# A change to a kernel

A Trainium2 kernel in raw Bass. Each change is traced through the code before it is run; then its result is given, and at the end why.

## The inputs

The reference program's inputs, by name, type and shape:

~~~text
L0_attn_hidden_states: float32 [1, 2048, 512]
L0_attn_w_in: float32 [1284, 512]
L0_attn_conv_w: float32 [768, 4]
L0_attn_conv_b: float32 [768]
L0_attn_A_log: float32 [4]
L0_attn_D: float32 [4]
L0_attn_dt_bias: float32 [4]
L0_attn_w_out: float32 [512, 512]
L0_attn_ln1_w: float32 [512]
L0_attn_ln2_w: float32 [512]
L0_attn_gate_w: float32 [1792, 512]
L0_attn_up_w: float32 [1792, 512]
L0_attn_down_w: float32 [512, 1792]
L0_ffn_qweight: int32 [512, 512]
L0_ffn_scales: float32 [512, 8]
L0_ffn_zeros: float32 [512, 8]
L0_ffn_lora_A: float32 [16, 512]
L0_ffn_lora_B: float32 [512, 16]
L0_ffn_bias: float32 [512]
~~~

## The kernel

This version passes the check below. Parts that the changes do not touch are left out, as marked.

~~~python
import itertools
from contextlib import ExitStack
import concourse.bass as bass
from concourse import mybir
ALU = mybir.AluOpType
ACT = mybir.ActivationFunctionType
F32 = mybir.dt.float32
F16 = mybir.dt.float16
BF16 = mybir.dt.bfloat16
I32 = mybir.dt.int32
AX_X = mybir.AxisListType.X
P = 128
# ... lines 13 to 23 left out
def build(nc, x_in, w_in_t, conv_w, conv_b, a_log, d_skip, dt_bias, w_out_t, ln1_w, ln2_w,
          gate_t, up_t, down_t, q_t, scales_t, zeros_t, lora_a, lora_b_t, bias, out):
    T, DM = x_in.shape
    KB = DM // P
# ... lines 28 to 34 left out
    INTER = gate_t.shape[1]
    RANK = lora_a.shape[0]
    ST = 512
    NS = T // ST
    CH = ST // P
    NCH = T // P
    PAIR = 2 * P
    NP = INTER // PAIR
    NC = 4
    assert ZB == H == KB == 4 and CB == 2 + H and NTAP == 4 and INTER % PAIR == 0
    LORA_SCALE = 1.0 / RANK
    ctx = ExitStack()
    with ctx:
        def sb(name, shape, dt=F32):
            return ctx.enter_context(nc.sbuf_tensor(name, shape, dt))
        def sem(name):
            return ctx.enter_context(nc.semaphore(name))
# ... lines 52 to 54 left out
        raw_gu = sb("raw_gu", [P, 2, KB, PAIR])
# ... lines 56 to 78 left out
        n1 = sb("n1", [P, DM])
# ... lines 80 to 103 left out
        s34 = stage[:, 4096:5120].rearrange("p (s k n) -> p s k n", s=2, k=2)
        s_tmp += [s34[:, n, :, :] for n in range(2)]
        def strassen_home(g, u, s_):
            return (g.rearrange("p (a k n) -> p a k n", a=2, k=KB), u.rearrange("p (a k n) -> p a k n", a=2, k=2),
                    s_.rearrange("p (a s k n) -> p a s k n", a=2, s=4, k=2))
        w_st = [strassen_home(n1[:, :].bitcast(F16), d_diag[:, :, :].rearrange("p h q -> p (h q)").bitcast(F16)[:, 0:512],
# ... lines 110 to 124 left out
        dw = raw_gu[:, :, :, :].rearrange("p g k n -> p (g k n)")[:, 0:NPC * NTAP * P].rearrange("p (b t q) -> p b t q", b=NPC, t=NTAP)
# ... lines 126 to 128 left out
        cT_all = raw_gu[:, :, :, :].rearrange("p g k n -> p (g k n)").bitcast(F16)
# ... lines 130 to 149 left out
        mx = sb("mx", [P, 2])
# ... lines 151 to 161 left out
        mxa3 = sb("mxa3", [P, 3])
        pw3 = sb("pw3", [P, 3])
# ... lines 164 to 168 left out
        sw3 = sb("sw3", [P, 3])
# ... lines 170 to 190 left out
        PS = ctx.enter_context(nc.psum_tensor("PS", [P, 8, 512], F32))
        B_P = (0, 1, 2)
        B_TA, B_TB, B_G, B_CS, B_YT, B_SS = range(2, 8)
        W_IN_PIECES = (slice(DI, DI + 2 * P), slice(DI + 2 * P, NPROJ), slice(0, DI))
        W_BANKS = ((4, 5), (6, 7))
        B_MAX = 6
        MAX_AT = (0, 2 * P)
        SLOTS = ((0, 1, 2), (3, 4), (5, 6, 7), (8, 9))
# ... lines 199 to 208 left out
        def bank(b):
            return PS[:, b, :]
        def heads(b):
            return PS[:, b, :].rearrange("p (h q) -> p h q", h=H)
# ... lines 213 to 225 left out
        e_max = sem("e_max"); e_maxT = sem("e_maxT"); e_max1 = sem("e_max1"); e_all = sem("e_all"); e_wsum = sem("e_wsum"); e_scale = sem("e_scale"); e_whi = sem("e_whi"); e_wlo = sem("e_wlo"); e_small = sem("e_small"); e_fhi = sem("e_fhi"); e_flo = sem("e_flo")
# ... lines 227 to 244 left out
        e_h2T, e_ncs, e_gu, e_tanh_g, e_silu_g, e_gated, e_gated_hi = (
            sem(n) for n in "e_h2T e_ncs e_gu e_tanh_g e_silu_g e_gated e_gated_hi".split())
        e_T, e_thi, e_tlo, e_norm, e_sadd, e_add, e_dn, e_ev, e_p1, = (
            sem(n) for n in "e_T e_thi e_tlo e_norm e_sadd e_add e_dn e_ev e_p1 ".split())
        e_gated_lo, e_down, e_acc, e_w_gu0, e_w_gu1d, e_w_hi, e_fold, e_mk = (
            sem(n) for n in "e_gated_lo e_down e_acc e_w_gu0 e_w_gu1d e_w_hi e_fold e_mk".split())
        e_scx, e_wscale, e_dsx, e_descale, e_c_var, e_c_rstd, e_c_scale = (
# ... lines 252 to 257 stand in the diff
        def put(key, done, b=None):
            b = next(turn) if b is None else b
            PLAN[key] = b, freed[b]
            freed[b] = done
        def put_proj(i, q):
            put(("proj", i, q), (e_conv, i * CB + q + 1) if q < CB else (e_sz, i * ZB + q - CB + 1))
        for q in range(NPL):
            put_proj(0, q)
            if q in (3, 5):
                c = NF + (q - 3) // 2
                put(("f", c), (e_x1, c + 1))
        for c in range(NCH):
            i, j = divmod(c, CH)
# ... lines 271 to 277 stand in the diff
                put(("gu", j, 0), (e_gated, j + 1), B_P[0])
                put(("gu", j, 1), (e_gated, j + 1), B_P[1])
            put(("w", c), (e_x2, c + 1), None if i + 1 < NS else B_P[2])
            if i + 1 < NS:
                for q in SLOTS[j][1:]:
                    put_proj(i + 1, q)
        PLAN["mx", 1] = B_SS, (e_state, NCH)
        def gu_bank(p, n, g):
            return PLAN["gu", n, g][0] if p == 0 and n < EARLY_GU else 2 * (n % 2) + g
        NU = (NP - 1) * 4
        UNITS = [(p, x, u) for p in range(1, NP)
# ... lines 289 to 292 left out
        DOWNS = [(0, c) for c in range(2 * CH, NCH)] + [(p, c) for p in range(1, NP - 1) for c in range(NCH)]
# ... lines 294 to 309 left out
        def downs_of(m):
            n = (4, 2, 1, 1)[m] if m < 4 else 4
            first = (0, 4, 6, 7)[m] if m < 4 else 8 + 4 * (m - 4)
            return list(range(first, first + n))
# ... lines 314 to 338 left out
        def _(sp_):
# ... lines 340 to 367 left out
            def load_pair(p):
                cols = bass.ds(p * PAIR, PAIR)
                if p > 1:
                    sp_.wait_ge(e_w_gu1d, p * 2 - 1)
                sp_.dma_start(raw_gu[:, 0, :, :], gate_v[:, :, cols]).then_inc(s_raw, 16)
                sp_.dma_start(raw_gu[:, 1, :, :], up_v[:, :, cols]).then_inc(s_raw, 16)
                if p > 1:
                    sp_.wait_ge(e_w_gu1d, p * 2)
                sp_.dma_start(raw_d[:, :, :], down_t[cols, :].rearrange("(b p) n -> p b n", p=P)).then_inc(s_raw, 16)
# ... lines 377 to 409 left out
            for c in range(NCH):
# ... lines 411 to 413 left out
                if c == 3 * CH + 1:
                    sp_.wait_ge(e_w_gu1d, 2)
# ... lines 416 to 422 left out
            for p in range(2, NP):
# ... lines 424 to 439 left out
        def _(po):
            n_self = [0]
            def chain(ins):
                n_self[0] += 1
                ins.then_inc(e_pool, 1)
# ... lines 445 to 464 left out
            def scan_c(c, j):
                cols = slice(j * P, (j + 1) * P)
# ... lines 467 to 469 left out
                po.tensor_tensor(xbc[s][:, 2:CB, cols], xbc[s][:, 2:CB, cols], ecs[:, j % 2, :, :], ALU.mult).then_inc(e_Cdec, 1)
# ... lines 471 to 565 left out
            def t_op(q, n):
# ... lines 567 to 580 left out
                elif n == 2:
                    po.tensor_tensor(t1, t3, t1, ALU.subtract).then_inc(e_T, 1)
# ... lines 583 to 585 left out
                elif n == 4:
                    po.wait_ge(e_T, 4 * q + 1)
                    po.tensor_tensor(t3, t2_, t3, ALU.subtract).then_inc(e_T, 1)
                elif n == 5:
                    po.wait_ge(e_T, 4 * q + 2)
                    po.tensor_tensor(t2_, t2_, t1, ALU.subtract).then_inc(e_T, 1)
# ... lines 592 to 594 left out
                else:
                    po.wait_ge(e_T, 4 * q + 3)
                    po.tensor_tensor(t4, t2_, t4, ALU.subtract).then_inc(e_T, 1)
            def s_adds(p):
                base = (p - 1) * 4
                a11, a12, a21, a22 = (raw_gu[:, g, k:k + 2, :] for g in range(2) for k in (0, 2))
# ... lines 601 to 605 left out
                po.tensor_tensor(s_tmp[2], a11, a21, ALU.subtract).then_inc(e_sadd, 1)
                po.wait_ge(e_sadd, base + 1)
                po.tensor_tensor(s_tmp[1], s_tmp[0], a11, ALU.subtract).then_inc(e_sadd, 1)
                po.wait_ge(e_sadd, base + 3)
                po.tensor_tensor(s_tmp[3], a12, s_tmp[1], ALU.subtract).then_inc(e_sadd, 1)
# ... lines 611 to 627 left out
            def unit(m):
# ... lines 629 to 632 left out
                if p + 1 < NP and n == 2:
# ... lines 634 to 658 left out
        def _(ac):
            def hi0(c, j):
                ac.wait_ge(e_x_scale, c + 1)
                if 0 < c <= NF:
                    ac.wait_ge(e_n0_tr, c)
                if c == NF:
                    ac.wait_ge(s_h1[1], 16)
                elif c > NF:
                    ac.wait_ge(s_n0T, (c - NF) * 16)
                for dst in ((n0[:, :],) if c < NF else (n0[:, :], n0_p[:, 0, :])):
                    last = ac.activation(dst, x_t[:, j, :], ACT.Identity, scale=r0[:, c:c + 1], bias=b0[:, c:c + 1])
                last.then_inc(e_n0_hi, 1)
            def tc0(c):
# ... lines 672 to 674 left out
                ac.activation(nT32[c % 2].rearrange("p k t -> p (k t)"), bank(B_TA), ACT.Copy).then_inc(e_n0T, 1)
# ... lines 676 to 688 left out
            def hi2(c, j):
# ... lines 690 to 692 left out
                ac.activation(h2n_p[:, 0, :], x2[:, j % 2, :], ACT.Copy, scale=r2[:, c:c + 1]).then_inc(e_h2_hi, 1)
# ... lines 694 to 700 left out
            def scan1(c, j):
                s = j % 2
                ac.wait_ge(e_xB_tr, c + 1)
                if c - 1 > 0:
                    ac.wait_ge(e_dstate, c - 1)
                ac.activation(tm[:, s, :, :], PS[:, B_TB, 0:2 * P].rearrange("p (a t) -> p a t", a=2), ACT.Copy).then_inc(e_xB_T, 1)
# ... lines 707 to 722 left out
            def scan2(c, j):
                s = j % 2
                ac.wait_ge(e_wv, c + 1)
                for h in range(H):
                    last = ac.activation(xds[:, s, h, :], tm[:, s, 0, :], ACT.Copy, scale=wv[:, s, h:h + 1])
                last.then_inc(e_xds, 1)
            def hi_gu(x):
                for g in range(2):
                    last = ac.activation(w_gu[0][:, g, :, x * P:(x + 1) * P], raw_gu[:, g, :, x * P:(x + 1) * P], ACT.Copy, scale=sw3[:, g:g + 1])
                return last
            def cut_a():
                ac.wait_ge(e_wscale, 1)
                hi_gu(0).then_inc(e_w_hi, 1)
# ... lines 736 to 742 left out
            def build_dw(b):
                for k in range(NTAP):
                    last = ac.activation(dw[:, b, k, :], ident[:, :], ACT.Copy, scale=cw[:, b, k:k + 1])
                last.then_inc(e_dw, 1)
            def conv_pre(b):
# ... lines 748 to 750 left out
                ac.activation(pre[:, w, 0:NTAP - 1], hist[:, b, :], ACT.Copy)
                ac.activation(pre[:, w, NTAP - 1:], bank(PLAN["proj", 0, b][0]), ACT.Copy).then_inc(e_conv, 1)
                ac.wait_ge(e_conv, b + 1)
                ac.activation(hist[:, b, :], pre[:, w, ST:], ACT.Copy).then_inc(e_hist, 1)
# ... lines 755 to 760 left out
            def conv(i, b):
# ... lines 762 to 767 left out
                ac.activation(pre[:, w, 0:NTAP - 1], hist[:, b, :], ACT.Copy)
                ac.activation(pre[:, w, NTAP - 1:], src, ACT.Copy)
# ... lines 770 to 772 left out
                ac.activation(hist[:, b, :], pre[:, w, ST:], ACT.Copy).then_inc(e_hist, 1)
# ... lines 774 to 778 left out
            def tanh_z(i, h):
                if i * ZB + h > 0:
                    ac.wait_ge(e_sz, i * ZB + h)
                ac.wait_ge(e_proj, i * NPL + CB + h + 1)
                ac.activation(th[:, 1, :], bank(PLAN["proj", i, CB + h][0]), ACT.Tanh, scale=d_ih[:, :]).then_inc(e_tanh_z, 1)
# ... lines 784 to 786 left out
            def slot_a(i, q):
                if q < CB:
                    conv(i, q)
                else:
                    tanh_z(i, q - CB)
# ... lines 792 to 794 left out
            def w_in_hi(piece):
                for k in range(KB):
                    last = ac.activation(w_in[0][:, k, piece], raw_in[:, k, piece], ACT.Copy, scale=lsw[:, k:k + 1])
                last.then_inc(e_whi, 1)
            def fold(g):
                if g == 0:
                    ac.wait_ge(s_raw, 48)
                for k in range(KB):
                    last = ac.activation(raw_gu[:, g, k, :], raw_gu[:, g, k, :], ACT.Copy, scale=ln2[:, k:k + 1])
                last.then_inc(e_fold, 1)
            def step(c):
                i, j = divmod(c, CH)
                a = c + 2 * CH
                if c > 0:
                    i_late, late = (c - 1) // CH + 1, SLOTS[(c - 1) % CH][1:]
                if c + 1 < NCH:
                    scan_ecs(c + 1, (c + 1) % CH)
                    scan1(c + 1, (c + 1) % CH)
                if c > 0 and i_late < NS:
                    for q in late[1:]:
                        slot_a(i_late, q)
                    slot_b(i_late, late[0])
                if a + 1 < NCH:
                    hi0(a + 1, (a + 1) % CH)
                if c > 0 and i_late < NS:
                    for q in late[1:]:
                        slot_b(i_late, q)
                if c > 0:
# ... lines 823 to 828 stand in the diff
                    scan2(c + 1, (c + 1) % CH)
                if c == 3 * CH:
                    t_his(0, 0, 1, 2, 3)
                renorm(c)
# ... lines 833 to 839 stand in the diff
                else:
                    gate_a(0, j)
                    gate_b(0, j)
                square(c, j)
                if i + 1 < NS:
                    slot_a(i + 1, SLOTS[j][1])
                if c in (2 * CH - 2, 2 * CH - 1):
# ... lines 847 to 851 left out
            def prologue():
                conv_pre(0)
                hi1(4, 0)
                for k in range(KB):
                    ac.activation(w_ffn[0][:, k, :], wf[:, k, :], ACT.Copy, scale=sw[:, 0:1]).then_inc(e_fhi, 1)
                conv_pre(1)
                hi0(6, 2)
# ... lines 859 to 863 left out
                hi1(5, 1)
                conv_post(1)
                hi0(7, 3)
                conv(0, 3)
                conv_post(2)
                conv(0, 4)
                tanh(0, 3)
# ... lines 871 to 885 stand in the diff
                ac.wait_ge(s_win[k], 16)
                ac.activation(stage[:, :].bitcast(BF16)[:, k * NPROJ:(k + 1) * NPROJ], raw_in[:, k, :], ACT.Abs, accum_out=mxk[:, k:k + 1]).then_inc(e_wsum, 1)
            ac.dma_start(zt[0:NG, :], zeros_t).then_inc(s_la, 16)
            ac.wait_ge(e_szero, 1)
            ac.dma_start(sel_rows[R_LORA:R_LORA + RANK, :], lora_a).then_inc(s_la, 16)
            ac.dma_start(al[:, :], a_log.broadcast_to([P, H])).then_inc(s_head, 16)
            ac.dma_start(ln1[:, :], ln1_w).then_inc(s_head, 16)
            ac.dma_start(cw[:, :, :], conv_w.rearrange("p (b t) -> p b t", b=CB)).then_inc(s_head, 16)
            hi0(0, 0)
            tc0(0)
            hi0(1, 1)
# ... lines 897 to 901 left out
            hi0(2, 2)
# ... lines 903 to 906 left out
            hi0(3, 3)
# ... lines 908 to 912 left out
            hi0(4, 0)
# ... lines 914 to 917 left out
            hi0(5, 1)
# ... lines 919 to 922 left out
            def dn_hi(p):
                ac.activation(w_dn[p % 2][:, 0, :, :], raw_d[:, :, :], ACT.Copy, scale=sw3[:, 2:3]).then_inc(e_w_hi, 1)
# ... lines 925 to 927 left out
            def norm(p, part):
                if part == 0:
                    ac.wait_ge(e_wscale, p + 1)
                for n in ((0, 1, 2), (3, 4, 5), (6, 7))[part]:
                    src = raw_gu[:, n // KB, n % KB, :]
                    last = ac.activation(src, src, ACT.Copy, scale=lsw3[:, n:n + 1])
                if part == 2:
                    last.then_inc(e_norm, 1)
            def hi_st(p, x, part):
                cols = slice(x * P, (x + 1) * P)
# ... lines 938 to 944 stand in the diff
                    ac.activation(s_[:, 0, 0, :, :], s_tmp[0][:, :, cols], ACT.Copy)
                    return ac.activation(s_[:, 0, 1, :, :], s_tmp[1][:, :, cols], ACT.Copy)
                return ac.activation(s_[:, 0, 2:4, :, :], s34[:, :, :, cols], ACT.Copy)
            def st_a(p, part):
                if part == 0:
                    if p > 1:
                        ac.wait_ge(e_gu, 2 * NS + 7 * (last_unit(p - 1, 0) + 1))
                    else:
                        ac.wait_ge(e_wo, NCH)
                last = hi_st(p, 0, part)
                if part == 2:
                    last.then_inc(e_w_hi, 1)
            def st_b(p, part):
# ... lines 958 to 963 left out
                if part == 2:
                    last.then_inc(e_w_hi, 1)
# ... lines 966 to 968 left out
            def t_hi(q, r_):
# ... lines 970 to 975 left out
                ac.activation(t_home(q, 0, r_), t_sum(q, r_), ACT.Copy).then_inc(e_thi, 1)
# ... lines 977 to 987 left out
            def hi_s(m, ab):
# ... lines 989 to 997 left out
                ac.activation(m_of(p, x)[:, 0, i, :], (c22 if ab else u3)[m % 2], ACT.Copy).then_inc(e_gated_hi, 1)
            def copy_p1(m):
# ... lines 1000 to 1004 left out
                ac.activation(p1s, p_bank(m, IP1), ACT.Copy).then_inc(e_p1, 1)
            def evict(d):
# ... lines 1007 to 1013 left out
                ac.activation(d_tmps[d % 3], bank(d_bank(d)), ACT.Copy, scale=d_d[:, p % 3:p % 3 + 1]).then_inc(e_ev, 1)
# ... lines 1015 to 1021 left out
            def gate_b(p, n):
                k = order_of(p)[n]
                ac.wait_ge(e_gated, n + 1)
                ac.activation(m_of(p, k // NS)[:, 0, k % NS, :], gp[:, n % 2, :], ACT.Copy).then_inc(e_gated_hi, 1)
# ... lines 1026 to 1035 left out
            for part in range(3):
                st_a(1, part)
# ... lines 1038 to 1044 left out
            def weight_work(p, n, part):
                if n == 0 and p > 1:
                    st_b(p, part)
                elif p + 1 < NP:
                    if n == 2:
                        norm(p + 1, part)
                    if n == 3:
                        st_a(p + 1, part)
# ... lines 1053 to 1102 left out
        def _(ve):
            n_self = [0]
            def chain(ins):
                n_self[0] += 1
                ins.then_inc(e_dve, 1)
                ve.wait_ge(e_dve, n_self[0])
            def link(ins, s, count):
                ins.then_inc(s, 1)
                ve.wait_ge(s, count)
# ... lines 1112 to 1119 left out
            def power_of_two(pw_, sw_, top, link_):
                link_(ve.tensor_scalar(top, top, TINY, None, ALU.max))
                link_(ve.tensor_scalar(pw_.bitcast(I32), top.bitcast(I32), 0x7F800000, None, ALU.bitwise_and))
                link_(ve.tensor_scalar(sw_.bitcast(I32), pw_.bitcast(I32), 0x7F800000, None, ALU.bitwise_xor))
                link_(ve.tensor_scalar(sw_, sw_, 2.0 ** (W_TOP - 1), None, ALU.mult))
            def stats(src, mv, stat, e_link, base, e_ve):
                link(ve.bn_stats(stat, src), e_link, base + 1)
                link(ve.bn_aggr(mv[:, 0:2], stat), e_link, base + 2)
# ... lines 1128 to 1132 left out
            def prep0(c, j):
                ve.wait_ge(s_x[j], (c * 1 + (CH - j)) * (16 // CH))
                stats(x_t[:, j, :], mv0[:, c, :], st6[:, 0, :], e_x_bn, c * 2, e_x_var)
# ... lines 1136 to 1139 left out
            def ffn_weight(k):
                s_, z = W_BANKS[k % 2]
                ve.wait_ge(s_q[k], 16)
                ve.wait_ge(e_parts, k + 1)
                chain(ve.scalar_tensor_tensor(wf[:, k, :], bank(s_), LORA_SCALE, q_raw[:, k, :], ALU.mult, ALU.mult))
                ve.scalar_tensor_tensor(wf[:, k, :], bank(z), LORA_SCALE, wf[:, k, :], ALU.mult, ALU.add).then_inc(e_wf, 1)
            def ffn_max():
# ... lines 1147 to 1149 left out
                ve.tensor_reduce(mx[:, 0:1], mxf[:, :], AX_X, ALU.max).then_inc(e_max, 1)
            def max_row(n):
                ve.wait_ge(e_maxT, n + 1)
                ve.tensor_reduce(mx1[:, n:n + 1], PS[0:1, B_MAX, MAX_AT[n]:MAX_AT[n] + P], AX_X, ALU.max).then_inc(e_max1, 1)
            def max_all(n):
                ve.wait_ge(e_all, n + 1)
                chain(ve.tensor_copy(mxa[:, n:n + 1], PS[:, B_MAX, MAX_AT[n] + P:MAX_AT[n] + P + 1]))
            def ffn_scale():
                max_all(0)
                power_of_two(pw[:, 0:1], sw[:, 0:1], mxa[:, 0:1], chain)
                ve.sem_inc(e_scale, 1)
                chain(ve.tensor_scalar(d_f[:, :], pw[:, 0:1], 0.5 * 2.0 ** -W_TOP / ACT_SCALE, None, ALU.mult))
            def ffn_lo():
                for k in range(KB):
                    ve.wait_ge(e_fhi, k + 1)
                    ve.scalar_tensor_tensor(w_ffn[1][:, k, :], wf[:, k, :], sw[:, 0:1], w_ffn[0][:, k, :],
                                            ALU.mult, ALU.subtract).then_inc(e_flo, 1)
            def w_in_bound():
# ... lines 1168 to 1170 left out
                ve.tensor_reduce(mx[:, 1:2], mxk[:, :], AX_X, ALU.max, apply_absolute_value=True).then_inc(e_max, 1)
            def w_in_scale():
                max_all(1)
                power_of_two(pw[:, 1:2], sw[:, 1:2], mxa[:, 1:2], chain)
# ... lines 1175 to 1187 left out
            def w_in_lo(n):
                ve.wait_ge(e_whi, n + 1)
                piece = W_IN_PIECES[n]
                for k in range(KB):
                    last = ve.scalar_tensor_tensor(w_in[1][:, k, piece], raw_in[:, k, piece], lsw[:, k:k + 1], w_in[0][:, k, piece],
                                                   ALU.mult, ALU.subtract)
                last.then_inc(e_wlo, 1)
            def lo(pair_, src):
                return ve.tensor_tensor(pair_[:, 1, :], src, pair_[:, 0, :], ALU.subtract)
            def lo0(c, j):
                ve.wait_ge(e_n0_hi, c + 1)
                lo(n0_p, n0[:, :]).then_inc(e_n0_lo, 1)
# ... lines 1200 to 1202 left out
            def lo2(c):
                ve.wait_ge(e_h2_hi, c + 1)
                ve.scalar_tensor_tensor(h2n_p[:, 1, :], x2[:, c % 2, :], r2[:, c:c + 1], h2n_p[:, 0, :],
                                        ALU.mult, ALU.subtract).then_inc(e_h2_lo, 1)
            def x1_stats(c, j, b):
                ve.wait_ge(e_ffn, c + 1)
                ve.wait_ge(*biased(c))
                link(ve.scalar_tensor_tensor(chunk_of(xs, c), bank(b), 0.5 / ACT_SCALE if c < NF else d_f[:, :], x_t[:, j, :], ALU.mult, ALU.add),
                     e_x1, c + 1)
                stats(chunk_of(xs, c), mv1[:, c, :], st6[:, 1, :], e_x1_bn, c * 2, e_x1_var)
            def cut_decay(i, k):
                base = i * 3
                rows = PS[:, B_TB, ROW_AT:ROW_AT + P]
                if k == 0:
                    ve.wait_ge(e_cs_col, i + 1)
                    ve.tensor_copy(cs_b[0:K_CS, :], rows[0:K_CS]).then_inc(e_cs_cut, 1)
                    ve.tensor_scalar(ncs[:, i % 2, :], PS[:, B_TB, COL_AT:COL_AT + NT], -1.0, None, ALU.mult).then_inc(e_ncs, 1)
                elif k == 1:
                    ve.wait_ge(e_cs_cut, base + 1)
                    ve.tensor_tensor(cs_r[0:3 * NT, :], rows[0:3 * NT], cs_b[0:3 * NT, :], ALU.subtract).then_inc(e_cs_cut, 1)
# ... lines 1223 to 1225 left out
                else:
                    ve.wait_ge(e_cs_cut, base + 3)
                    ve.tensor_tensor(cs_b[0:NT, :], cs_r[0:NT, :], cs_b[0:NT, :], ALU.subtract).then_inc(e_cs_b, 1)
# ... lines 1229 to 1232 left out
            def scan1(c, j):
                s = j % 2
                ve.wait_ge(e_G, c + 1)
                ve.wait_ge(e_Ld, c + 1)
                if c - 1 > 0:
                    ve.wait_ge(e_Y, c - 1)
                for h in range(H):
                    last = ve.scalar_tensor_tensor(S[:, s, h, :], heads(B_G)[:, h, :], dt[:, (c // CH) % 2, j * H + h:j * H + h + 1], Ld[:, h, :],
                                                   ALU.mult, ALU.mult)
                last.then_inc(e_S, 1)
            def gate_y(c, j):
                cols = slice(j * P, (j + 1) * P)
# ... lines 1245 to 1247 left out
                y = szs[(c // CH) % 2][:, :, cols]
                ve.scalar_tensor_tensor(y, heads(B_YT), d_ih[:, :], y, ALU.mult, ALU.mult).then_inc(e_y, 1)
            def advance(c, j):
# ... lines 1251 to 1253 left out
                for h in range(H):
                    last = ve.scalar_tensor_tensor(state[:, h, :], state[:, h, :], ecs[:, s, h, P - 1:P], heads(B_SS)[:, h, :],
# ... lines 1256 to 1263 left out
            def taps(i, b, beside=None):
# ... lines 1265 to 1267 left out
                for k in range(NTAP - 1):
                    if k > 0:
                        ve.wait_ge(e_tapx, base + k)
                    ins = ve.scalar_tensor_tensor(xbc[i % 2][:, b, :], pre[:, w, k:k + ST], cw[:, b, k:k + 1], xbc[i % 2][:, b, :],
                                                  ALU.mult, ALU.add)
                    ins.then_inc(e_tapx if k < NTAP - 2 else e_taps, 1)
# ... lines 1274 to 1278 left out
            def silu_z(i, h):
                ve.wait_ge(e_tanh_z, i * ZB + (h + 1))
                ve.scalar_tensor_tensor(szs[i % 2][:, h, :], th[:, 1, :], 1.0, bank(PLAN["proj", i, CB + h][0]), ALU.add, ALU.mult).then_inc(e_sz, 1)
            def maximum_gu(g):
                ve.wait_ge(e_fold, g + 1)
                return ve.tensor_reduce(mx3[:, g:g + 1], raw_gu[:, g, :, :], mybir.AxisListType.XY, ALU.max, apply_absolute_value=True)
# ... lines 1285 to 1287 left out
            def bound_g(p, g):
                if g == 0:
                    ve.wait_ge(s_raw, (p + 1) * 48)
                ve.tensor_reduce(mk[:, g * KB:(g + 1) * KB], raw_gu[:, g, :, :], AX_X, ALU.max, apply_absolute_value=True).then_inc(e_mk, 1)
            def bounds(p):
                rows = mk[:, 0:2 * KB].rearrange("p (g k) -> p g k", g=2)
                ve.tensor_reduce(mx3[:, 2:3], raw_d[:, :, :], mybir.AxisListType.XY, ALU.max, apply_absolute_value=True)
                ve.wait_ge(e_mk, p * 2)
                chain(ve.tensor_tensor(rows, rows, ln2[:, :].unsqueeze(1).broadcast_to([P, 2, KB]), ALU.mult))
                ve.tensor_reduce(mx3[:, 0:2], rows, AX_X, ALU.max, apply_absolute_value=True).then_inc(e_max, 1)
            def mx_bank(p):
                return PLAN["mx", p][0] if p < 2 else B_MX
            def bound_row(p):
# ... lines 1301 to 1315 stand in the diff
                ve.sem_inc(e_wscale, 1)
            def lo_gu(x):
                cols = slice(x * P, (x + 1) * P)
                for g in range(2):
                    last = ve.scalar_tensor_tensor(w_gu[1][:, g, :, cols], raw_gu[:, g, :, cols], sw3[:, g:g + 1], w_gu[0][:, g, :, cols],
                                                   ALU.mult, ALU.subtract)
                return last
            def cut_a():
# ... lines 1324 to 1350 stand in the diff
            def t_los(q, *rows):
                for r_ in rows:
                    t_lo(q, r_)
            def softplus(i, k):
                base = i * N_SP
                v, m, u, s1, s2, q = (sp[:, n, :] for n in range(6))
                def rep(t):
# ... lines 1358 to 1360 left out
                if k == 0:
                    ve.wait_ge(e_dt_mm, i + 1)
                    ve.scalar_tensor_tensor(four(v), four(PS[:, B_TB, DT_AT:DT_AT + NT]), d_i[:, :], rep(dtb), ALU.mult, ALU.add).then_inc(e_spx, 1)
# ... lines 1364 to 1399 left out
            def slot_a(i, q, beside=None):
                if q < CB:
                    taps(i, q, beside)
                else:
                    silu_z(i, q - CB)
# ... lines 1405 to 1407 left out
            def prologue():
                lo1(4, 0)
                ffn_lo()
                prep0(7, 3)
# ... lines 1412 to 1414 left out
                lo0(6, 2)
# ... lines 1416 to 1424 left out
                x1_stats(6, 2, PLAN["f", 6][0])
                lo0(7, 3)
                silu(0, 2)
                taps(0, 4)
                silu(0, 3)
                prep0(8, 0)
# ... lines 1431 to 1446 stand in the diff
                a = c + 2 * CH
                late = ()
                if c > 0:
                    i_late = (c - 1) // CH + 1
                    if i_late < NS:
                        late = SLOTS[(c - 1) % CH][1:]
# ... lines 1453 to 1457 left out
                if late:
                    slot_a(i_late, late[0], {1: 3, 2: 12}.get(j))
# ... lines 1460 to 1464 left out
                    for q in late[1:]:
                        slot_a(i_late, q, {1: 6}.get(j))
                    slot_b(i_late, late[0])
                if a < NCH:
                    x1_stats(a, a % CH, PLAN["f", a][0])
                for q in late[1:]:
                    slot_b(i_late, q)
                if a + 1 < NCH:
# ... lines 1473 to 1478 stand in the diff
                if c + 1 < NCH:
                    weights(c + 1, (c + 1) % CH)
                    scan1(c + 1, (c + 1) % CH)
                if c == 3 * CH:
                    t_los(0, 0, 1, 2, 3)
                if c == 3 * CH + 2:
# ... lines 1485 to 1494 left out
                if a + 2 < NCH:
                    prep0(a + 2, (a + 2) % CH)
# ... lines 1497 to 1507 left out
                if i + 1 < NS:
                    slot_a(i + 1, SLOTS[j][0], {1: 9}.get(j))
# ... lines 1510 to 1518 left out
                if i + 1 < NS:
                    slot_b(i + 1, SLOTS[j][0])
# ... lines 1521 to 1528 left out
            prep0(0, 0)
# ... lines 1530 to 1532 left out
            prep0(1, 1)
            ffn_weight(1)
            prep0(2, 2)
            ffn_weight(2)
            ffn_weight(3)
            prep0(3, 3)
            ffn_max()
            x1_stats(0, 0, B_P[0])
            max_row(0)
            x1_stats(1, 1, B_P[1])
            lo1(0, 0)
            prep0(4, 0)
            x1_stats(2, 2, B_P[0])
# ... lines 1546 to 1553 stand in the diff
            lo1(3, 3)
            w_in_lo(0)
            x1_stats(4, 0, B_P[0])
            small_scales()
            w_in_lo(1)
            x1_stats(5, 1, B_P[1])
            prep0(6, 2)
            def descale(p):
                back = 2.0 ** -W_TOP / ACT_SCALE
                ve.tensor_scalar(dgh[:, p % 2:p % 2 + 1], pw3[:, 0:1], 0.5 * back, None, ALU.mult)
                link(ve.tensor_scalar(d_tmp[:, :], pw3[:, 0:1], pw3[:, 1:2], pw3[:, 2:3], ALU.mult, ALU.mult), e_dsx, p + 1)
                ve.tensor_scalar(d_d[:, p % 3:p % 3 + 1], d_tmp[:, :], 0.5 * back * back / GATED_SCALE * 2.0 ** -W_TOP, None, ALU.mult).then_inc(e_descale, 1)
            def gate_up(p, n):
# ... lines 1567 to 1571 left out
                link(ve.scalar_tensor_tensor(gt[:, w, :], gt[:, w, :], 1.0, bank(gu_bank(p, n, 0)), ALU.add, ALU.mult), e_silu_g, s + 1)
                ve.scalar_tensor_tensor(gp[:, w, :], gt[:, w, :], GATED_SCALE, bank(gu_bank(p, n, 1)), ALU.mult, ALU.mult).then_inc(e_gated, 1)
            def gate_lo(p, n):
# ... lines 1575 to 1577 left out
                ve.tensor_tensor(lo_, gp[:, n % 2, :], hi, ALU.subtract).then_inc(e_gated_lo, 1)
# ... lines 1579 to 1597 left out
            def lo_s(m, ab):
# ... lines 1599 to 1601 left out
                ve.tensor_tensor(lo_, (c22 if ab else u3)[m % 2], hi, ALU.subtract).then_inc(e_gated_lo, 1)
            def unit(m):
# ... lines 1604 to 1607 left out
                    finish_b(m - 1)
                    lo_s(m - 1, 0)
                ve.wait_ge(e_p1, m + 1)
                ve.wait_ge(e_gu, 2 * NS + base + 2)
                ve.tensor_tensor(c11, p1s, p_bank(m, IP2), ALU.add).then_inc(e_add, 1)
                if m > 0:
                    lo_s(m - 1, 1)
# ... lines 1615 to 1620 stand in the diff
                ve.scalar_tensor_tensor(th_s[0], th_s[0], 1.0, c11, ALU.add, ALU.mult).then_inc(e_silu_g, 1)
                if m == NU - 1:
                    tail(0)
                ve.wait_ge(e_gu, 2 * NS + base + 4)
                ve.wait_ge(e_add, base + 2)
                ve.tensor_tensor(u3[k], u2, p_bank(m, IP7), ALU.add).then_inc(e_add, 1)
                if n == 0:
                    st_b(p)
                    dn_lo(p)
                if p + 1 < NP:
                    if n == 1:
                        bound_g(p + 1, 0)
# ... lines 1633 to 1648 stand in the diff
                    tail(2)
                    c_lo(0, 0)
                ve.wait_ge(e_gu, 2 * NS + base + 6)
                ve.wait_ge(e_add, base + 4)
                ve.tensor_tensor(u4, u4, p_bank(m, IP3), ALU.add).then_inc(e_add, 1)
                if m == NU - 1:
                    tail(3)
                    c_lo(1, 1)
                ve.wait_ge(e_gu, 2 * NS + base + 7)
                ve.tensor_tensor(u3[k], u3[k], p_bank(m, IP4), ALU.subtract).then_inc(e_add, 1)
                if p + 1 < NP and n == 1 and m > 1:
                    bound_row(p + 1)
            def tail(t):
                ve.wait_ge(e_down, 2 * CH + t + 1)
                ve.wait_ge(*added(DOWNS.index((NP - 2, t))))
                link(ve.scalar_tensor_tensor(chunk_of(xs, t), bank(tail_bank(t)), d_d[:, (NP - 1) % 3:(NP - 1) % 3 + 1], chunk_of(xs, t), ALU.mult, ALU.add),
# ... lines 1665 to 1668 left out
            def c_lo(c, k):
                ve.wait_ge(e_cn_hi, c + 1)
                lo(c_np[k], c_n[k]).then_inc(e_cn_lo, 1)
            def c_out(c, k):
                ve.wait_ge(e_cffn, c + 1)
                ve.wait_ge(e_c_bias, c + 1)
                if c >= NC:
# ... lines 1676 to 1687 stand in the diff
            t_los(2, 0, 1)
            down(1)
            t_los(2, 2, 3)
            gate_up(0, EARLY_GU + 3)
            gate_lo(0, EARLY_GU + 3)
            for m in range(NU):
                unit(m)
# ... lines 1695 to 1711 left out
        def _(pe):
            def product(out_, lhs, rhs, n_k, first=True, last=True):
                todo = [(k, a, b) for k in range(n_k) for a, b in PARTS]
                for n, (k, a, b) in enumerate(todo):
                    ins = pe.matmul(out_, lhs(a, b, k), rhs(a, b, k), start=first and n == 0, stop=last and n == len(todo) - 1)
                return ins
            def ffn_parts(k):
                s_, z = W_BANKS[k % 2]
                cols = slice(k * P, (k + 1) * P)
                if k >= 2:
                    pe.wait_ge(e_wf, k - 1)
                pe.matmul(bank(s_), sel_rows[:, cols], sc[:, :], start=True, stop=True)
                if k == 0:
                    pe.wait_ge(e_zs, 1)
                pe.matmul(bank(z), sel_rows[:, cols], w_rows[:, :], start=True, stop=True).then_inc(e_parts, 1)
# ... lines 1727 to 1733 left out
            def proj(i, q):
                b, freed = PLAN["proj", i, q]
                at = DI + q * P if q < CB else (q - CB) * P
                tokens = slice(i * ST, (i + 1) * ST)
# ... lines 1738 to 1748 left out
            def steps(i):
# ... lines 1750 to 1753 left out
                for j in range(CH):
                    last = product(PS[:, B_TB, DT_AT + j * H:DT_AT + (j + 1) * H],
# ... lines 1756 to 1758 left out
            def csm(i):
# ... lines 1760 to 1762 left out
                pe.matmul(PS[:, B_TB, COL_AT:COL_AT + NT], tri[:, :], dA[:, 0, 0:NT], start=True, stop=True)
                pe.matmul(PS[0:K_CS, B_TB, ROW_AT:ROW_AT + P], dA[:, :, :].rearrange("p r n -> p (r n)")[:, 0:K_CS], tri[:, :],
                          start=True, stop=True).then_inc(e_cs_col, 1)
            def s1(c):
                i, j = divmod(c, CH)
                cols = slice(j * P, (j + 1) * P)
# ... lines 1769 to 1779 left out
                for n in range(2):
                    last = pe.transpose(PS[:, B_TB, n * P:(n + 1) * P], xbc[i % 2][:, n, cols], ident[:, :])
# ... lines 1782 to 1788 left out
            def s1_bc(c):
                i, j = divmod(c, CH)
                cols = slice(j * P, (j + 1) * P)
# ... lines 1792 to 1795 left out
                pe.matmul(heads(B_G), xbc[i % 2][:, 1, cols], xbc[i % 2][:, 2:CB, cols], start=True, stop=True).then_inc(e_G, 1)
# ... lines 1797 to 1803 left out
            def s2_state(c, j):
                s = j % 2
                cols = slice(j * P, (j + 1) * P)
# ... lines 1807 to 1809 left out
                for h in range(H):
                    last = pe.matmul(heads(B_YT)[:, h, :], state[:, h, :], xbc[(c // CH) % 2][:, 2 + h, cols], start=False, stop=h == H - 1)
# ... lines 1812 to 1855 left out
            def bound_turn(p):
                pe.wait_ge(e_max, 2 + p + 1)
                if p < 2:
                    pe.wait_ge(*PLAN["mx", p][1])
                elif p == 2:
                    pe.wait_ge(e_acc, 2 * CH)
                else:
                    pe.wait_ge(e_wscale, p)
                b = PLAN["mx", p][0] if p < 2 else B_MX
                pe.transpose(PS[0:3, b, 0:P], mx3[:, :], ident[:, :]).then_inc(e_maxT, 1)
            def bound_spread(p):
                b = PLAN["mx", p][0] if p < 2 else B_MX
                pe.wait_ge(e_max1, 2 + p + 1)
                pe.matmul(PS[:, b, P:P + 3], ones3[:, :], mdg[:, :], start=True, stop=True).then_inc(e_all, 1)
            def step(c):
# ... lines 1871 to 1881 left out
                if c + 1 < NCH:
                    s1_bc(c + 1)
                if i + 1 < NS:
                    proj(i + 1, SLOTS[j][0])
                    if j == 0:
                        steps(i + 1)
                    if j == 2 and c < 2 * CH:
# ... lines 1889 to 1898 stand in the diff
                    for q in SLOTS[j][1:]:
                        proj(i + 1, q)
            def keep_warm(n):
                for _ in range(n):
                    pe.matmul(bank(B_SS), junk[:, 0:P], junk[:, :], start=True, stop=True)
            def first_t0(c):
                pe.wait_ge(e_n0_hi, c + 1)
                if c > 0:
                    pe.wait_ge(e_n0T, c)
                for k in range(KB):
                    last = pe.transpose(PS[:, B_TA, k * P:(k + 1) * P], n0[:, k * P:(k + 1) * P], ident[:, :])
# ... lines 1910 to 1919 left out
            def max_turn(n):
                pe.wait_ge(e_max, n + 1)
                pe.transpose(PS[0:1, B_MAX, MAX_AT[n]:MAX_AT[n] + P], mx[:, n:n + 1], ident[:, :]).then_inc(e_maxT, 1)
            def max_spread(n):
                pe.wait_ge(e_max1, n + 1)
                pe.matmul(PS[:, B_MAX, MAX_AT[n] + P:MAX_AT[n] + P + 1], tri[0:1, :], mx1[0:1, n:n + 1], start=True, stop=True).then_inc(e_all, 1)
# ... lines 1926 to 1954 left out
            def gate_up(p, n):
                k = order_of(p)[n]
                i, x = k % NS, k // NS
                if n == 0:
                    pe.wait_ge(e_w_gu0, 1)
                if k == NS:
                    pe.wait_ge(e_w_gu1d, 1)
# ... lines 1962 to 1978 left out
            def gated_product(b, p, c):
                i, t = divmod(c, CH)
                cols = slice(t * P, (t + 1) * P)
                pe.wait_ge(e_w_gu1d, p * 2 + 2)
                pe.wait_ge(*tile_lo(p, i))
                return product(bank(b), lambda a, b_, kb: m_of(p, kb)[:, a, i, cols], lambda a, b_, kb: w_dn[p % 2][:, b_, kb, :], 2)
            def down(i):
                for t in range(CH):
# ... lines 1987 to 1989 left out
                    if n == CH - 1:
                        pe.wait_ge(e_wscale, 2)
                    gated_product(4 + t, 0, n).then_inc(e_down, 1)
            gate_up(0, EARLY_GU)
            bound_spread(1)
# ... lines 1995 to 2005 left out
            def seventh(m, idx):
                p, x, u = UNITS[m]
                g, up_, s_ = w_st[x]
# ... lines 2009 to 2018 left out
                lhs, rhs = {
                    IP1: (lambda a, k: g[:, a, k, :], lambda a, k: h2_part(a, k, i)),
                    IP2: (lambda a, k: g[:, a, k + 2, :], lambda a, k: h2_part(a, k + 2, i)),
                    IP6: (lambda a, k: s_[:, a, 1, k, :], lambda a, k: tt[a][:, T2, k, :]),
                    IP7: (lambda a, k: s_[:, a, 2, k, :], lambda a, k: tt[a][:, T3, k, :]),
                    IP5: (lambda a, k: s_[:, a, 0, k, :], lambda a, k: tt[a][:, T1, k, :]),
                    IP3: (lambda a, k: s_[:, a, 3, k, :], lambda a, k: h2_part(a, k + 2, i + 1)),
                    IP4: (lambda a, k: up_[:, a, k, :], lambda a, k: tt[a][:, T4, k, :]),
                }[idx]
                product(p_bank(m, idx), lambda a, b, k: lhs(a, k), lambda a, b, k: rhs(b, k), 2).then_inc(e_gu, 1)
# ... lines 2029 to 2035 stand in the diff
                seventh(m, IP1)
                if p + 1 < NP and m % 4 == 2:
                    bound_spread(p + 1)
                seventh(m, IP2)
# ... lines 2040 to 2045 stand in the diff
                if m == NU - 1:
                    down_tail(0)
                seventh(m, IP7)
                if len(ds) > 1:
                    down_in_unit(ds[len(ds) // 2])
                if m == NU - 1:
# ... lines 2052 to 2060 left out
                if p + 1 < NP and m % 4 == 1:
                    bound_turn(p + 1)
                seventh(m, IP4)
            def down_tail(t):
                if t == 0:
                    pe.wait_ge(e_wscale, NP)
# ... lines 2067 to 2076 left out
                gated_product(tail_bank(t), NP - 1, t).then_inc(e_down, 1)
# ... lines 2078 to 2127 left out
~~~

## The check

Each version is built for the chip and then run in the instruction-level simulator with its race detector on. The run must end, and the outputs must be finite and agree with the reference within bounds. A version can fail by a data race, a semaphore race, a deadlock, NaN or inf, wrong values, a read of memory that it has not written, or a refusal by the build. The simulator fills memory that was never written with NaN and refuses most reads of bytes that still belong to an earlier tile.

## Change 1, to the kernel above

~~~diff
--- before.py
+++ after.py
@@ -252,6 +252,7 @@
             sem(n) for n in "e_scx e_wscale e_dsx e_descale e_c_var e_c_rstd e_c_scale".split())
         e_cn_hi, e_cn_lo, e_cffn, e_c_bias, e_out, e_c_bn = (
             sem(n) for n in "e_cn_hi e_cn_lo e_cffn e_c_bias e_out e_c_bn".split())
+        W_HI_G = [4 * p - 1 for p in range(NP)]
         PLAN = {}
         freed = {B_P[0]: (e_x1, NF - 1), B_P[1]: (e_x1, NF), B_P[2]: (e_n0T, NF)}
         turn = itertools.cycle((B_P[2], B_P[0], B_P[1]))
@@ -271,7 +272,7 @@
             if c + 2 * CH < NCH:
                 put(("f", c + 2 * CH), (e_x1, c + 2 * CH + 1))
             if c == 2 * CH + 2:
-                put(("mx", 0), (e_wscale, 1))
+                put(("mx", 0), (e_scx, 1))
             if i + 1 < NS:
                 put_proj(i + 1, SLOTS[j][0])
             else:
@@ -823,6 +824,8 @@
                     hi2(c - 1, (c - 1) % CH)
                 if c + 1 < NCH:
                     scan_decay(c + 1, (c + 1) % CH)
+                if j == 2 and i + 1 < NS:
+                    slot_a(i + 1, SLOTS[j][0])
                 if a < NCH:
                     hi1(a, a % CH)
                 if c + 1 < NCH:
@@ -833,7 +836,8 @@
                 if c == 3 * CH + 2:
                     t_his(1, 0, 1, 2, 3)
                 if i + 1 < NS:
-                    slot_a(i + 1, SLOTS[j][0])
+                    if j != 2:
+                        slot_a(i + 1, SLOTS[j][0])
                     slot_b(i + 1, SLOTS[j][0])
                     if j == 0:
                         sp_exp(i + 1)
@@ -871,15 +875,15 @@
                 hi1(6, 2)
                 conv(0, 5)
                 tanh(0, 4)
+                hi0(8, 0)
                 tanh_z(0, 0)
                 tanh(0, 5)
+                tanh_z(0, 1)
                 scan_ecs(0, 0)
                 scan1(0, 0)
                 scan_decay(0, 0)
-                hi0(8, 0)
+                tanh_z(0, 2)
                 hi1(7, 3)
-                tanh_z(0, 1)
-                tanh_z(0, 2)
                 scan2(0, 0)
                 tanh_z(0, 3)
             def w_in_sum(k):
@@ -938,7 +942,9 @@
                 g, u, s_ = w_st[x]
                 if part == 0:
                     ac.wait_ge(e_norm, p)
-                    ac.activation(g[:, 0, :, :], raw_gu[:, 0, :, cols], ACT.Copy)
+                    first = ac.activation(g[:, 0, :, :], raw_gu[:, 0, :, cols], ACT.Copy)
+                    if x == 0:
+                        first.then_inc(e_w_hi, 1)
                     return ac.activation(u[:, 0, :, :], raw_gu[:, 1, 2:4, cols], ACT.Copy)
                 if part == 1:
                     ac.wait_ge(e_sadd, p * 4)
@@ -1301,15 +1307,13 @@
                 ve.wait_ge(e_maxT, 2 + p + 1)
                 chain(ve.tensor_reduce(mr[:, :], PS[0:3, mx_bank(p), 0:P], AX_X, ALU.max))
                 ve.tensor_scalar(mdg[:, :], ident[0:3, 0:3], mr[:, :], None, ALU.mult).then_inc(e_max1, 1)
+            def scale_link(p, n):
+                return lambda ins: link(ins, e_scx, p * 5 + next(n))
+            def scale_read(p):
+                ve.wait_ge(e_all, 2 + p + 1)
+                scale_link(p, itertools.count(1))(ve.tensor_copy(mxa3[:, :], PS[:, mx_bank(p), P:P + 3]))
             def scales(p):
-                n = [0]
-                def lk(ins):
-                    n[0] += 1
-                    link(ins, e_scx, p * 5 + n[0])
-                ve.wait_ge(e_all, 2 + p + 1)
-                lk(ve.tensor_copy(mxa3[:, :], PS[:, mx_bank(p), P:P + 3]))
-                power_of_two(pw3[:, :], sw3[:, :], mxa3[:, :], lk)
-                assert n[0] == 5
+                power_of_two(pw3[:, :], sw3[:, :], mxa3[:, :], scale_link(p, itertools.count(2)))
                 if p > 0:
                     l3 = lsw3[:, :].rearrange("p (g k) -> p g k", g=2)
                     chain(ve.tensor_tensor(l3, sw3[:, 0:2].unsqueeze(2).broadcast_to([P, 2, KB]), ln2[:, :].unsqueeze(1).broadcast_to([P, 2, KB]), ALU.mult))
@@ -1324,27 +1328,34 @@
                 ve.wait_ge(e_w_hi, 1)
                 lo_gu(0).then_inc(e_w_gu0, 1)
             def dn_lo(p):
-                ve.wait_ge(e_w_hi, p * 3 + 2)
+                ve.wait_ge(e_w_hi, W_HI_G[p] + 3)
                 hi, lo_ = (w_dn[p % 2][:, a, :, :] for a in range(2))
                 ve.scalar_tensor_tensor(lo_, raw_d[:, :, :], sw3[:, 2:3], hi, ALU.mult, ALU.subtract).then_inc(e_w_gu1d, 1)
             def cut_b():
                 ve.wait_ge(e_w_hi, 2)
                 lo_gu(1).then_inc(e_w_gu1d, 1)
                 dn_lo(0)
-            def lo_st(x):
+            def lo_g(x):
+                cols = slice(x * P, (x + 1) * P)
+                g = w_st[x][0]
+                return ve.tensor_tensor(g[:, 1, :, :], raw_gu[:, 0, :, cols], g[:, 0, :, :], ALU.subtract)
+            def lo_sums(x):
                 cols = slice(x * P, (x + 1) * P)
                 g, u, s_ = w_st[x]
-                ve.tensor_tensor(g[:, 1, :, :], raw_gu[:, 0, :, cols], g[:, 0, :, :], ALU.subtract)
-                ve.tensor_tensor(u[:, 1, :, :], raw_gu[:, 1, 2:4, cols], u[:, 0, :, :], ALU.subtract)
                 for n in range(2):
                     ve.tensor_tensor(s_[:, 1, n, :, :], s_tmp[n][:, :, cols], s_[:, 0, n, :, :], ALU.subtract)
-                return ve.tensor_tensor(s_[:, 1, 2:4, :, :], s34[:, :, :, cols], s_[:, 0, 2:4, :, :], ALU.subtract)
+                ve.tensor_tensor(s_[:, 1, 2:4, :, :], s34[:, :, :, cols], s_[:, 0, 2:4, :, :], ALU.subtract)
+                return ve.tensor_tensor(u[:, 1, :, :], raw_gu[:, 1, 2:4, cols], u[:, 0, :, :], ALU.subtract)
+            def st_g(p):
+                ve.wait_ge(e_w_hi, W_HI_G[p])
+                lo_g(0).then_inc(e_w_gu0, 1)
             def st_a(p):
-                ve.wait_ge(e_w_hi, p * 3)
-                lo_st(0).then_inc(e_w_gu0, 1)
+                ve.wait_ge(e_w_hi, W_HI_G[p] + 1)
+                lo_sums(0).then_inc(e_w_gu0, 1)
             def st_b(p):
-                ve.wait_ge(e_w_hi, p * 3 + 1)
-                lo_st(1).then_inc(e_w_gu1d, 1)
+                ve.wait_ge(e_w_hi, W_HI_G[p] + 2)
+                lo_g(1)
+                lo_sums(1).then_inc(e_w_gu1d, 1)
             def t_lo(q, r_):
                 ve.wait_ge(e_thi, 4 * q + r_ + 1)
                 ve.tensor_tensor(t_home(q, 1, r_), t_sum(q, r_), t_home(q, 0, r_), ALU.subtract).then_inc(e_tlo, 1)
@@ -1431,16 +1442,16 @@
                 taps(0, 5)
                 x1_stats(7, 3, PLAN["f", 7][0])
                 silu(0, 4)
+                lo0(8, 0)
                 silu_z(0, 0)
                 silu(0, 5)
+                silu_z(0, 1)
+                prep0(9, 1)
                 lo1(6, 2)
-                lo0(8, 0)
                 weights(0, 0)
-                silu_z(0, 1)
+                silu_z(0, 2)
+                scan1(0, 0)
                 lo1(7, 3)
-                silu_z(0, 2)
-                prep0(9, 1)
-                scan1(0, 0)
                 silu_z(0, 3)
             def step(c):
                 i, j = divmod(c, CH)
@@ -1473,6 +1484,8 @@
                     lo0(a + 1, (a + 1) % CH)
                 if a < NCH and not gate_mid:
                     gate_y(c, j)
+                if c == 2 * CH + 2:
+                    scale_read(0)
                 if c > 0:
                     lo2(c - 1)
                 advance(c, j)
@@ -1546,8 +1559,8 @@
             lo1(1, 1)
             ffn_scale()
             w_in_bound()
+            max_row(1)
             x1_stats(3, 3, B_P[1])
-            max_row(1)
             prep0(5, 1)
             w_in_scale()
             lo1(2, 2)
@@ -1615,6 +1628,7 @@
                 ve.wait_ge(e_gu, 2 * NS + base + 3)
                 ve.tensor_tensor(u2, p1s, p_bank(m, IP6), ALU.add).then_inc(e_add, 1)
                 if p + 1 < NP and n == 2 and m > 2:
+                    scale_read(p + 1)
                     scales(p + 1)
                     descale(p + 1)
                 ve.wait_ge(e_tanh_g, 2 * NS + 2 * m + 1)
@@ -1633,16 +1647,19 @@
                         bound_g(p + 1, 1)
                         bounds(p + 1)
                     if n == 3:
-                        st_a(p + 1)
+                        st_g(p + 1)
                 if m == NU - 1:
                     tail(1)
                 ve.wait_ge(e_gu, 2 * NS + base + 5)
                 ve.tensor_tensor(u4, u2, p_bank(m, IP5), ALU.add).then_inc(e_add, 1)
                 ve.wait_ge(e_add, base + 3)
                 ve.tensor_tensor(c22[k], u3[k], p_bank(m, IP5), ALU.add).then_inc(e_add, 1)
+                if p + 1 < NP and n == 3:
+                    st_a(p + 1)
                 if m == 1:
                     bound_row(2)
                     t_los(3, 0, 1, 2, 3)
+                    scale_read(2)
                     scales(2)
                     descale(2)
                 if m == NU - 1:
@@ -1676,12 +1693,14 @@
                     ve.wait_ge(s_o[k], (c // NC) * 16)
                 ve.scalar_tensor_tensor(o_t[k], bank(k), d_f[:, :], chunk_of(xs, c), ALU.mult, ALU.add).then_inc(e_out, 1)
             gate_up(0, EARLY_GU)
+            scale_read(1)
             scales(1)
             descale(1)
             gate_lo(0, EARLY_GU)
             gate_up(0, EARLY_GU + 1)
             gate_lo(0, EARLY_GU + 1)
             down(0)
+            st_g(1)
             st_a(1)
             gate_up(0, EARLY_GU + 2)
             gate_lo(0, EARLY_GU + 2)
@@ -1889,10 +1908,11 @@
                         csm(i + 1)
                 else:
                     gate_up(0, j)
+                if c == 2 * CH + 2:
+                    bound_spread(0)
                 w(c)
                 if c == 2 * CH + 2:
                     csm(i + 1)
-                    bound_spread(0)
                 if c == NCH - 1:
                     bound_turn(1)
                 if i + 1 < NS:
@@ -2029,7 +2049,7 @@
             def unit(m):
                 p, x, u = UNITS[m]
                 if x == 0:
-                    pe.wait_ge(e_w_gu0, p + 1)
+                    pe.wait_ge(e_w_gu0, 2 * p)
                 else:
                     pe.wait_ge(e_w_gu1d, p * 2 + 1)
                 ds = downs_of(m)
@@ -2040,6 +2060,8 @@
                 down_in_unit(ds[0])
                 if p == 1:
                     pe.wait_ge(e_tlo, 8 * (u + 1))
+                if x == 0:
+                    pe.wait_ge(e_w_gu0, 2 * p + 1)
                 seventh(m, IP6)
                 if len(ds) > 2:
                     down_in_unit(ds[1])
~~~

### Trace

**Step 1, hunks in order.**
- `W_HI_G = [4 * p - 1 ...]`: new thresholds for `e_w_hi`.
- `put(("mx", 0), (e_scx, 1))`: the event that frees the mx bank (one of 0, 1, 2).
- ACT `step`: `slot_a(i + 1, SLOTS[2][0])`, which is `conv(i+1, 5)`, moves up when j == 2.
- ACT `prologue`: `hi0(8, 0)`, `tanh_z(0, 1)`, `tanh_z(0, 2)` move.
- ACT `hi_st`: an extra `e_w_hi` increment for x == 0.
- DVE `scales` splits into `scale_read` (`mxa3`, `e_scx`) and the rest.
- DVE `lo_st` splits into `lo_g` and `lo_sums`; `st_g` adds an `e_w_gu0` increment; `dn_lo`, `st_a`, `st_b` get new thresholds.
- DVE `prologue` is reordered, including `prep0(9, 1)`.
- DVE `step` 10 gains `scale_read(0)`; `max_row(1)` moves before `x1_stats(3, 3, ...)`.
- DVE `unit` and the calls before it place `scale_read`, `st_g` and `st_a`.
- PE: `bound_spread(0)` moves before `w(10)`; `unit` waits on `e_w_gu0` at 2p, then 2p+1.

**Step 2, `e_w_hi` counts.** The old p=0 total is 2: `cut_a` gives 1, and `dn_lo(0)` was satisfied at 2. Old `st_a(1)` waited 3, `st_b(1)` 4, `dn_lo(1)` 5. The new ACT sequence for p=1 is first g copy 3, `st_a` part 2 gives 4, `st_b` part 2 gives 5, `dn_hi` gives 6. The DVE waits are 3, 4, 5, 6 from `W_HI_G[1] = 3`. For p=2 they are 7, 8, 9, 10, and 4·2−1 = 7. For p=0, −1+3 = 2, as before. Every p adds exactly four, so the counts agree through NP−1.

**Step 3, `e_w_gu0` counts.** `cut_a` gives 1, `st_g(1)` 2, `st_a(1)` 3, `st_g(2)` 4, `st_a(2)` 5. PE waits 2p, then 2p+1, hence 2/3 and 4/5. `gate_up` at p=0 still waits for 1. One engine makes all the increments, so no other increment can meet a wait.

**Step 4, does PE read an unfinished half?** Between the two waits PE runs IP1 and IP2, whose left operand is only `g[:, a, ...]`. Both halves of g exist at 2p: ACT's hi precedes `e_w_hi` at 4p−1, and `lo_g(0)` increments after it. IP6, IP7, IP5 and IP3 use `s_` and IP4 uses `up_`; all come after `pe.wait_ge(e_w_gu0, 2 * p + 1)`. `lo_sums` puts its increment on its last instruction, and the Vector queue is strict FIFO.

**Step 5, is g overwritten early?** ACT's part 0 waits `e_gu` for the last unit of x=0 in the previous pair before writing g. `st_g` follows it through `e_w_hi`. `raw_gu` was normalised before `ac.wait_ge(e_norm, p)`, and the same chain carries that to DVE. The reload waits `e_w_gu1d, p * 2 - 1`, which `st_b` raises after both `lo_g(1)` and `lo_sums(1)`. The sums' hi halves are written in parts 1 and 2, and part 2 carries the increment that `st_a` awaits. The copies and subtractions keep their operands and partitions, so legality is unchanged.

**Step 6, can the later `st_a(p + 1)` stall?** It moves later on DVE, behind c22, at n == 3. The old DVE already waited for all of ACT's parts at the earlier point, so ACT cannot need the instructions between. PE's next x=0 unit needs `st_g`, then `st_a`, both in DVE's preceding unit. No cycle appears.

**Step 7, the `e_scx` chain.** `scale_read(p)` makes 5p+1. `power_of_two` has four `link_` calls, and `count(2)` gives 5p+2 to 5p+5. The shared iterator advances once per call. Pairs: `scale_read(1)` before `scales(1)`, `scale_read(2)` at m == 1, `scale_read(p + 1)` at n == 2 with m > 2. For p=0 the read is in step 10; the call of `scales(0)` is left out. Its old `e_all` wait needed the spread after `w(10)`, so it plausibly follows the new read, but the line is unseen. `mxa3` is touched by nothing else printed in between.

**Step 8, bank of mx 0.** The turns after it are proj(3,5), w(10), proj(3,6); the last takes the same bank and waits `(e_scx, 1)`. That increment is on the very `tensor_copy` that reads columns P to P+3, and `bound_row(0)` read the transpose earlier through `e_max1`. The reads are complete before PE writes, so no same-bank collision arises.

**Step 9, does moving the spread close a cycle?** DVE in step 10 waits `e_all` 3. PE reaches the spread after `s1_bc(11)` and `proj(3, 5)`. The latter's bank was w(9)'s, freed by `(e_x2, 10)`. That x2 must precede `lo2(9)`, and nothing printed stands between `scale_read(0)` and `lo2(9)`, so it is earlier. PE also needs `e_max1` 3 from `bound_row(0)`, whose call is left out. A PE instruction before the spread that waited for `lo2(9)` or `advance(10)` would hang; PE lines 1871 to 1881 are unseen. The printed lines show none, so this stays the main residual risk.

**Step 10, ACT's earlier `conv(i+1, 5)`.** It waits for PE's proj(i+1,5), which precedes `w(c)`. ACT work now behind it is `hi1(a)`, with a = c+8 two super-tiles ahead, plus `scan2(c+1)` and `renorm(c)`. None feeds proj of tile i+1. For c=2 the bank waits `(e_x2, 2)`, from an earlier step's w. The order of convs, (i+1,4) then (i+1,5), is kept, so the `e_conv` counts hold.

**Step 11, prologue.** ACT's `tanh_z(0,1)` needs `e_sz` 1; DVE's `silu_z(0,0)` needs only `tanh_z(0,0)` and precedes `silu(0,5)`. `tanh_z(0,2)` needs `e_sz` 2, and `silu_z(0,1)` is before `weights`. `weights` needs the ACT scan work placed before `tanh_z(0,2)`. DVE `scan1` needs `e_Ld`, and `scan_decay` is earlier on ACT. `lo0(8,0)` follows `hi0(8,0)` with no loop. Banks: proj(0,7) waits conv 6, proj(0,8) waits `e_x1` 8, proj(0,9) waits `e_sz` 1, all reachable. `prep0(9,1)` now precedes `lo1(6,2)`; its slot is free after x1(5), but where SP issues the load is left out.

**Step 12, `max_row(1)`.** It needs PE's `max_turn(1)`, which needs `w_in_bound`, directly before. ffn(3) uses bank 1, freed by x1(1). Only PE work needing x1(3) before that turn would hang, and its order is unseen.

**Step 13, weighing.** Every printed count, bank release and operand closes. The riskiest new access is PE's IP1/IP2 read of g before the sums exist, closed by `pe.wait_ge(e_w_gu0, 2 * p)` with `lo_g(0).then_inc(e_w_gu0, 1)`. What remains is a possible deadlock through unprinted orders around `scale_read(0)` and `prep0(9, 1)`. The forecast is a pass.

Verdict before the run: it passes the check (chance of passing: 80 in 100).

### Result

The version passed the check. It also gave the right result on a Trainium2 chip.

## Why change 1 passed

A near version produced NaN or inf:

~~~text
NonfiniteError: n1 has 229 nan elements, 1.397705078125%
~~~

From that version to this one:

~~~diff
--- before.py
+++ after.py
@@ -1701,4 +1701,5 @@
             gate_lo(0, EARLY_GU + 1)
             down(0)
+            st_g(1)
             st_a(1)
             gate_up(0, EARLY_GU + 2)
~~~

The easiest place to break was the first trip of the split. Inside `unit`, `st_g(p + 1)` and `st_a(p + 1)` serve pair 2 and later. Pair 1 gets both from straight-line calls after `down(0)`: `st_g(1)`, then `st_a(1)`. The old `lo_st(0)` wrote all low halves. Now only `lo_g(0)` writes `g[:, 1, :, :]`, and `st_a` runs just `lo_sums(0)`.

The first `w_st` entry puts g in `n1[:, :].bitcast(F16)`. Without `st_g(1)`, `st_a(1)` raises `e_w_gu0` from 1 to 2, which meets `pe.wait_ge(e_w_gu0, 2 * p)` at p = 1. IP1 then takes `g[:, 1, k, :]` as an operand, though it still holds old `n1` bytes read as fp16. The message names `n1`; 229 of 16384 elements is 1.397705078125%, so the count fits one 128×128 block. That the reader was IP1 in the first unit is likely; the message names no instruction.

With the NaN ignored, PE's wait for 3 before IP6 would find 2, since `st_g(2)` comes only at n == 3: likely a hang, not run.

The deciding rule is in the code: a count proves only the writes before its increments. Here `lo_g(0)` raises 2 and `lo_sums(0)` raises 3.

The trace in hindsight. The forecast was right. Steps 3 and 4 decided it: `st_g(1)` makes 2, and the left operands of IP1 and IP2 come only from g.

Step 2, "Every p adds exactly four": p = 0 adds two, as that step says earlier; the thresholds still match. Step 5, "ACT's part 0 waits `e_gu`": that is for p > 1; pair 1 waits `ac.wait_ge(e_wo, NCH)`.

Steps 7, 9, 11 and 12 rested on left-out lines: the call of `scales(0)`, PE's order before the spread, the body of `weights`, the load for `prep0(9, 1)`, and the place of the turn for `max_row(1)`. The pass settles those doubts for the simulator, and the chip run gave the right result as well.

To carry over. When one producer step is split into two with an increment each, check that every call site, including the straight-line first trip outside the loop, calls both parts, and which bytes each count then vouches for.
